# Reassigning PSUM banks in the preparation phase of a GNN residual-layernorm kernel, with a bank argument for the warm-up matmuls

A Trainium2 kernel in raw Bass, reviewed for correctness before it was run.

## The reference

~~~python
import numpy as np
import jax
import jax.numpy as jnp
def _softmax(x, axis=-1):
    return jax.nn.softmax(x, axis=axis)
def _gelu(x):
    return jax.nn.gelu(x, approximate=True)
def _silu(x):
    return jax.nn.silu(x)
def _sigmoid(x):
    return jax.nn.sigmoid(x)
def _layernorm(x, axis=-1, eps=1e-05):
    m = jnp.mean(x, axis=axis, keepdims=True)
    v = jnp.var(x, axis=axis, keepdims=True)
    return (x - m) / jnp.sqrt(v + eps)
def _scatter_add(tgt, idx, src, axis=0):
    return tgt.at[idx].add(src)
def _segment_sum(src, seg, n):
    return jax.ops.segment_sum(src, seg, n)
kernel_name = 'mk_gnn_resnorm_d1_gnn_r32_854637'
def setup_inputs(seed: int=0):
    np.random.seed(seed)
    _w = jnp.asarray
    def _rec_inputs():
        import jax
        import jax.numpy as jnp
        _gk = jax.random.key(seed)
        x = -0.000202 + 1 * jax.random.normal(jax.random.fold_in(_gk, 1), (50000, 128), jnp.float32)
        src = jax.random.randint(jax.random.fold_in(_gk, 2), (25000,), 0, 50000, jnp.int32)
        dst = jax.random.randint(jax.random.fold_in(_gk, 3), (25000,), 0, 50000, jnp.int32)
        _o = jnp.argsort(dst, stable=True)
        src = src[_o]
        dst = dst[_o]
        edge_attr_128 = -5.16925e-05 + 1.00005 * jax.random.normal(jax.random.fold_in(_gk, 11), (25000, 128), jnp.float32)
        return (x, src, dst, edge_attr_128)
    x, src, dst, edge_attr_128 = _rec_inputs()
    def _L0_gnn_setup():
        import jax, jax.numpy as jnp
        import numpy as np
        N_NODES = 50000
        N_EDGES = 25000
        D = 128
        key = jax.random.key(seed)
        ks = jax.random.split(key, 6)
        node_feat = jax.random.normal(ks[0], (N_NODES, D), dtype=jnp.float32)
        edge_index = jax.random.randint(ks[1], (2, N_EDGES), 0, N_NODES, dtype=jnp.int64)
        edge_attr = jax.random.normal(ks[2], (N_EDGES, D), dtype=jnp.float32)
        W1 = jax.random.normal(ks[3], (D, 2 * D), dtype=jnp.float32) * (1.0 / np.sqrt(D))
        b1 = jnp.zeros((2 * D,), dtype=jnp.float32)
        W2 = jax.random.normal(ks[4], (2 * D, D), dtype=jnp.float32) * (1.0 / np.sqrt(2 * D))
        b2 = jnp.zeros((D,), dtype=jnp.float32)
        return {'node_feat': node_feat, 'edge_index': edge_index, 'edge_attr': edge_attr, 'W1': W1, 'b1': b1, 'W2': W2, 'b2': b2}
    _L0_gnn_all = _L0_gnn_setup()
    _L0_gnn_in = {k: v for k, v in _L0_gnn_all.items() if k in ('W1', 'b1', 'W2', 'b2')}
    del _L0_gnn_all
    return {'x': x, 'src': src, 'dst': dst, 'edge_attr_128': edge_attr_128, 'L0_gnn_W1': _L0_gnn_in['W1'], 'L0_gnn_b1': _L0_gnn_in['b1'], 'L0_gnn_W2': _L0_gnn_in['W2'], 'L0_gnn_b2': _L0_gnn_in['b2']}
def reference(x, src, dst, edge_attr_128, L0_gnn_W1, L0_gnn_b1, L0_gnn_W2, L0_gnn_b2):
    import jax
    import jax.numpy as jnp
    def _L0_gnn_ref(node_feat, edge_index, edge_attr, W1, b1, W2, b2):
        import jax, jax.numpy as jnp
        import numpy as np
        N_NODES = 50000
        N_EDGES = 25000
        D = 128
        src = edge_index[0]
        dst = edge_index[1]
        msg = jax.nn.relu(node_feat[src] + edge_attr)
        agg = jax.ops.segment_sum(msg, dst, num_segments=node_feat.shape[0])
        h = node_feat + agg
        h = jax.nn.relu(h @ W1 + b1) @ W2 + b2
        return jax.nn.relu(h)
    edge_index = jnp.stack([src, dst])
    x = _layernorm(x + _L0_gnn_ref(x, edge_index, edge_attr_128, L0_gnn_W1, L0_gnn_b1, L0_gnn_W2, L0_gnn_b2), axis=-1)
    return x
_drawn_inputs = setup_inputs
def setup_inputs(seed=0):
    import zlib
    import numpy as np
    out = dict(_drawn_inputs(seed))
    spreads = {'L0_gnn_b1': (0.0, 0.1), 'L0_gnn_b2': (0.0, 0.1)}
    factors = {}
    for name, (base, spread) in spreads.items():
        noise = np.random.default_rng([zlib.crc32(name.encode()), seed]).standard_normal(out[name].shape)
        drawn = base * np.exp(spread * noise) if base else spread * noise
        out[name] = jnp.asarray(drawn.astype(out[name].dtype))
    for name, factor in factors.items():
        out[name] = (out[name] * factor).astype(out[name].dtype)
    return out
~~~

## The kernel before

This version failed with a data race:

~~~text
PsumBankConflict: PSUM bank conflict (core 0): DVE READ(prep_ps0) and the earlier PE WRITE(prep_ps0) both use PSUM bank 5, partitions 0-31, and nothing orders them: the earlier instruction is PE instruction #3 and engine DVE is only synchronized with PE instructions through #1. Two engines may not access one 2048-byte PSUM bank within the same 32-partition quadrant at the same time, reads included and whether or not their bytes overlap (here partitions 0-97 on PE and 0-97 on DVE): the bank is one single-ported RAM per partition and the hardware does not arbitrate. On trn2 the NEFF runs to completion and NRT reports TRAINIUM_NC_ERROR_TYPE_PSUM_COLLISION (NRT_EXEC_COMPLETED_WITH_ERR, code 1004), a colliding read can return corrupted data and a colliding Activation or DVE write is mostly dropped; measured for every pairing of a PE write, an Activation read or write and a DVE read or write in one block, clean across quadrants and across banks. Order the two with a semaphore wait, or put them on different banks. (neuron-cc's scheduler fences such pairs, in a pass concourse does not run; Tile serializes the accesses to each PSUM bank.)
Prior Instruction I-252 :  PE Matmult wait:S[row_holds_ready]>=3 out=[dt.float32@prep_ps0_set+256:[[512, 98], [1, 201]]] in=[dt.float32@dst_rows_f_set:[[202, 125], [1, 201]], dt.float32@row_holds_set+196:[[392, 125], [1, 98]]] start_tensor_calc=True stop_tensor_calc=True tile_size=(128, 128) tile_position=(0, 0)  update:S[row_found]++1
[cut]
~~~

Parts that the change does not touch are left out, as marked.

~~~python
import concourse.bass as bass
from concourse import mybir
from contextlib import ExitStack
FP32 = mybir.dt.float32
FP32R = mybir.dt.float32r
INT32 = mybir.dt.int32
ALU = mybir.AluOpType
ACT = mybir.ActivationFunctionType
AX_X = mybir.AxisListType.X
LN_EPS = 1e-5
T = 4
G = 128 * T
P0 = [0, 44, 86, 128]
K = len(P0) - 1
WP = max(P0[k + 1] - P0[k] for k in range(K))
EW = 128
ROWS = 125
FAR = float(1 << 20)
EB, XB, ZB, YB, SB = 6, 6, 6, 4, 4
X_FIRST, X_AHEAD = 3, 5
SEL_FIRST = 1
WARM_UP, WARM_UP_MAIN = 3, 2
GATHER_AHEAD = 3
EA_FIRST, EA_AHEAD = 1, 5
def rows(dram, g, c):
    base = c["LAST_BASE"] if g == c["GROUPS"] - 1 else g * G
    return dram[bass.ds(base, G), :].rearrange("(p t) d -> p t d", t=T)
def window_starts(nc, g, c):
    _, starts = nc.values_load_multi_w_load_instructions(
        c["starts_row"][0:1, bass.ds(g, 1), 0:K].rearrange("a g k -> a (g k)"), engines=(mybir.EngineType.SP,),
        min_val=0, max_val=c["LAST_WINDOW"])
    return starts
def start_x(sp, x, g, slot, c):
    sp.dma_start(c["x_sb"][:, slot, :, :], rows(x, g, c)).then_inc(c["x_loaded"][slot], 16)
def start_edge_attr(sp, edge_attr, starts, slot, c):
    for k in range(K):
        sp.dma_start(c["pre_msg"][:, slot, k, :], edge_attr[bass.ds(starts[k], EW), :]).then_inc(c["ea_loaded"][slot], 16)
def start_gather(nc, x, g, k, c):
    nc.gpsimd.indirect_dma_start(
        out=c["x_src"][:, g % EB, k, :], out_offset=None, in_=x,
        in_offset=bass.IndirectOffsetOnAxis(ap=c["src_of"][:, g, k:k + 1], axis=0)).then_inc(c["xsrc_loaded"][g % EB], 16)
def select(nc, g, c):
    nc.vector.tensor_tensor(c["sel"][:, g % EB, :, :], c["node_in_range"][:, :, :].to_broadcast([128, K, T * WP]),
                            c["dst_of"][:, g:g + 1, :].rearrange("p a k -> p k a").to_broadcast([128, K, T * WP]),
                            ALU.is_equal).then_inc(c["sel_ready"], 1)
def keep_warm(nc, times, c):
    out = c["prep_ps"][0][:, 0:2 * 128]
    for _ in range(times):
        nc.tensor.matmul(out, c["w1_sb"][:, 0:128], c["w2_sb"][:, :, :].rearrange("p h n -> p (h n)"), start=True, stop=True)
def prepare(nc, x, edge_attr, dst, pairs, w1, b1, w2, b2, c, sb, sem):
    edges, = dst.shape
    ROW = edges // ROWS
    GROUPS, LAST_BASE, LAST_WINDOW, HC = c["GROUPS"], c["LAST_BASE"], c["LAST_WINDOW"], c["HC"]
    assert ROWS * ROW == edges and max(ROWS, GROUPS) <= 128
    ident, eps_col, b2_sb, node_in_range = c["ident"], c["eps_col"], c["b2_sb"], c["node_in_range"]
    prep_ps = c["prep_ps"]
    window_ps = [c["h2_ps"][0], c["h2_ps"][1], c["h1T_ps"][0]]
    found_ps = [prep_ps[0][0:GROUPS, 0:ROW + 1], prep_ps[1][0:GROUPS, 0:ROW + 1],
                prep_ps[0][0:GROUPS, 256:256 + ROW + 1], prep_ps[1][0:GROUPS, 256:256 + ROW + 1]]
    sums_ps = c["h1T_ps"][1].rearrange("p t n -> p (t n)")[0:1, 0:2]
    starts_ps = c["h1T_ps"][1].rearrange("p t n -> p (t n)")[0:1, 2:2 + K * GROUPS]
    ones_col = sb("ones_col", [128, 1])
    last_window = sb("last_window", [GROUPS, 1])
    row_of = sb("row_of", [ROWS, 1])
    lowest = sb("lowest", [ROWS, 1])
    highest = sb("highest", [ROWS, 1])
    first_of = sb("first_of", [ROWS, 1])
    next_of = sb("next_of", [ROWS, 1])
    dst_rows = sb("dst_rows", [ROWS, ROW], INT32)
    dst_next = sb("dst_next", [ROWS, 1], INT32)
    dst_rows_f = sb("dst_rows_f", [ROWS, ROW + 2])
    unsorted = sb("unsorted", [ROWS, ROW])
    node_row = sb("node_row", [ROWS, K + 1, GROUPS])
    row_before = sb("row_before", [ROWS, K + 1, GROUPS])
    row_holds = sb("row_holds", [ROWS, K + 1, GROUPS])
    range_node = sb("range_node", [GROUPS, K + 1])
    before_in_row = sb("before_in_row", [GROUPS, K + 1, ROW])
    in_row = sb("in_row", [GROUPS, K + 1])
    edge_start = sb("edge_start", [GROUPS, K + 1])
    window_start = sb("window_start", [GROUPS, K])
    window_start_i = sb("window_start_i", [GROUPS, K], INT32)
    window = sb("window", [GROUPS, K, EW, 2])
    window_dst = sb("window_dst", [GROUPS, K, EW])
    too_many = sb("too_many", [GROUPS, K])
    violations = sb("violations", [128, 2])
    general_f = sb("general_f", [1, 1])
    table_mark = sb("table_mark", [128, 1])
    dst_loaded = sem("dst_loaded")
    next_loaded = sem("next_loaded")
    weights_loaded = sem("weights_loaded")
    pool_consts = sem("pool_consts")
    ident_ready = sem("ident_ready")
    vec = sem("vec")
    eps_ready = sem("eps_ready")
    dst_f_ready = sem("dst_f_ready")
    row_of_ready = sem("row_of_ready")
    row_holds_ready = sem("row_holds_ready")
    row_found = sem("row_found")
    start_ready = sem("start_ready")
    starts_ready = sem("starts_ready")
    starts_summed = sem("starts_summed")
    starts_row_ready = sem("starts_row_ready")
    window_loaded = [sem(f"window_loaded{k}") for k in range(K)]
    window_dst_ready = sem("window_dst_ready")
    src_T_ready = sem("src_T_ready")
    dst_T_ready = sem("dst_T_ready")
    src_of_ready = sem("src_of_ready")
    flags_ready = sem("flags_ready")
    flags_summed = sem("flags_summed")
    with nc.Block() as block:
        @block.sync
        def _(sp):
            sp.dma_start(dst_rows[:, :], dst.rearrange("(r e) -> r e", e=ROW)).then_inc(dst_loaded, 16)
            sp.dma_start(c["w1_sb"][:, :], w1).then_inc(weights_loaded, 16)
            sp.dma_start(c["w2_sb"][:, :, :], w2.rearrange("(c p) n -> p c n", p=128)).then_inc(weights_loaded, 16)
            for h in range(HC):
                sp.dma_start(c["b1_sb"][:, h:h + 1], b1[h * 128:(h + 1) * 128].rearrange("(p a) -> p a", a=1)).then_inc(weights_loaded, 16)
            sp.dma_start(b2_sb[:, 0, :], b2.rearrange("(a n) -> a n", a=1).to_broadcast([128, b2.shape[0]])).then_inc(weights_loaded, 16)
            for g in range(X_FIRST):
                start_x(sp, x, g, g, c)
            sp.wait_ge(starts_row_ready, 1)
            for g in range(EA_FIRST):
                start_edge_attr(sp, edge_attr, window_starts(nc, g, c), g, c)
            sp.wait_ge(weights_loaded, 16 * (3 + HC))
        @block.gpsimd
        def _(pool):
            nc.gpsimd.iota(row_of[:, :], pattern=[[0, 1]], base=0, channel_multiplier=1,
                           allow_small_or_imprecise_dtypes=True).then_inc(pool_consts, 1)
            nc.gpsimd.iota(node_row[:, :, :], pattern=[[0, K + 1], [G, GROUPS]], base=0, channel_multiplier=0,
                           allow_small_or_imprecise_dtypes=True).then_inc(pool_consts, 1)
            nc.gpsimd.iota(range_node[:, :], pattern=[[0, K + 1]], base=0, channel_multiplier=G,
                           allow_small_or_imprecise_dtypes=True).then_inc(pool_consts, 1)
            nc.gpsimd.memset(ident[:, :], 0.0).then_inc(pool_consts, 1)
            pool.wait_ge(pool_consts, 4)
            nc.gpsimd.affine_select(out=ident[:, :], in_=ident[:, :], compare_op=ALU.not_equal, fill=1.0,
                                    base=0, pattern=[[-1, 128]], channel_multiplier=1).then_inc(ident_ready, 1)
            nc.gpsimd.iota(node_in_range[:, 0, :].rearrange("p (t q) -> p t q", t=T), pattern=[[1, T], [T, WP]], base=0,
                           channel_multiplier=0, allow_small_or_imprecise_dtypes=True).then_inc(pool_consts, 1)
            for k in range(K):
                pool.wait_ge(start_ready, k + 1)
                nc.gpsimd.indirect_dma_start(
                    out=window[:, k, :, :].rearrange("g e a -> g (e a)"), out_offset=None, in_=pairs,
                    in_offset=bass.IndirectOffsetOnAxis(ap=window_start_i[:, k:k + 1], axis=0)).then_inc(window_loaded[k], 16)
            for k in range(K):
                pool.wait_ge(src_of_ready, k + 1)
                start_gather(nc, x, 0, k, c)
        @block.vector
        def _(dve):
            chain = [0]
            def link(ins):
                chain[0] += 1
                ins.then_inc(vec, 1)
                dve.wait_ge(vec, chain[0])
            nc.vector.memset(eps_col[:, :], LN_EPS).then_inc(eps_ready, 1)
            nc.vector.memset(ones_col[:, :], 1.0)
            nc.vector.memset(violations[:, :], 0.0)
            nc.vector.memset(last_window[:, :], float(LAST_WINDOW))
            dve.wait_ge(pool_consts, 1)
            nc.vector.tensor_scalar(lowest[:, :], row_of[:, :], FAR, -1.0, ALU.mult, ALU.add)
            nc.vector.tensor_scalar(highest[:, :], row_of[:, :], -(ROWS - 1.5), FAR, ALU.add, ALU.mult)
            nc.vector.tensor_scalar(dst_rows_f[:, 0:1], row_of[:, :], float(ROW), None, ALU.mult).then_inc(row_of_ready, 1)
            dve.wait_ge(pool_consts, 2)
            for k in range(K + 1):
                nc.vector.tensor_scalar(node_row[:, k, :], node_row[:, k, :], float(LAST_BASE), float(T * P0[k]), ALU.min, ALU.add)
            dve.wait_ge(pool_consts, 3)
            for k in range(K + 1):
                last = nc.vector.tensor_scalar(range_node[:, k:k + 1], range_node[:, k:k + 1], float(LAST_BASE), float(T * P0[k]),
                                               ALU.min, ALU.add)
            link(last)
            dve.wait_ge(dst_loaded, 16)
            nc.vector.tensor_tensor(first_of[:, :], dst_rows[:, 0:1], lowest[:, :], ALU.min)
            dve.wait_ge(next_loaded, 32)
            link(nc.vector.tensor_tensor(next_of[:, :], dst_next[:, :], highest[:, :], ALU.max))
            for ks in (slice(0, 1), slice(1, K + 1)):
                link(nc.vector.tensor_scalar(row_before[:, ks, :], node_row[:, ks, :], first_of[:, 0:1], None, ALU.is_gt))
                for k in range(K + 1)[ks]:
                    nc.vector.scalar_tensor_tensor(row_holds[:, k, :], node_row[:, k, :], next_of[:, 0:1], row_before[:, k, :],
                                                   ALU.is_le, ALU.mult).then_inc(row_holds_ready, 1)
            for k in range(K + 1):
                dve.wait_ge(row_found, k + 1)
                link(nc.vector.tensor_scalar(before_in_row[:, k, :], found_ps[k][:, 1:ROW + 1], range_node[:, k:k + 1], None,
                                             ALU.is_lt, ALU.add, accum_out=in_row[:, k:k + 1]))
                if k < K:
                    nc.vector.scalar_tensor_tensor(window_start_i[:, k:k + 1], found_ps[k][:, 0:1], in_row[:, k:k + 1],
                                                   last_window[:, :], ALU.add, ALU.min).then_inc(start_ready, 1)
                last = nc.vector.tensor_tensor(edge_start[:, k:k + 1], found_ps[k][:, 0:1], in_row[:, k:k + 1], ALU.add)
                if k == K - 1:
                    link(last)
                    nc.vector.tensor_scalar(window_start[:, :], edge_start[:, 0:K], float(LAST_WINDOW), None,
                                            ALU.min).then_inc(starts_ready, 1)
            link(last)
            link(nc.vector.tensor_tensor(too_many[:, :], edge_start[:, 1:K + 1], window_start[:, :], ALU.subtract))
            link(nc.vector.tensor_scalar(too_many[:, :], too_many[:, :], float(EW), None, ALU.is_gt))
            nc.vector.reduce_max(violations[0:GROUPS, 1:2], too_many[:, :], AX_X)
            dve.wait_ge(starts_summed, 1)
            nc.vector.tensor_copy(c["starts_row"][:, :, 0:K].rearrange("a g k -> a k g"),
                                  starts_ps.rearrange("a (k g) -> a k g", k=K)).then_inc(starts_row_ready, 1)
            def window_nodes(k):
                dve.wait_ge(window_loaded[k], 16)
                nc.vector.tensor_scalar(window_dst[:, k, :], window[:, k, :, 1], range_node[:, k:k + 1], None,
                                        ALU.subtract).then_inc(window_dst_ready, 1)
            def source_nodes(k):
                dve.wait_ge(src_T_ready, k + 1)
                nc.vector.tensor_copy(c["src_of"][:, :, k], window_ps[k][:, 0, 0:GROUPS]).then_inc(src_of_ready, 1)
            def target_nodes(k):
                dve.wait_ge(dst_T_ready, k + 1)
                return nc.vector.tensor_copy(c["dst_of"][:, :, k], window_ps[k][:, 1, 0:GROUPS])
            window_nodes(0)
            source_nodes(0)
            dve.wait_ge(dst_f_ready, 1)
            link(nc.vector.tensor_copy(dst_rows_f[:, ROW + 1:ROW + 2], dst_next[:, :]))
            link(nc.vector.tensor_tensor(unsorted[:, :], dst_rows_f[:, 1:ROW + 1], dst_rows_f[:, 2:ROW + 2], ALU.is_gt))
            window_nodes(1)
            source_nodes(1)
            nc.vector.reduce_max(violations[0:ROWS, 0:1], unsorted[:, :], AX_X).then_inc(flags_ready, 1)
            target_nodes(0)
            window_nodes(2)
            source_nodes(2)
            target_nodes(1)
            link(target_nodes(2))
            dve.wait_ge(flags_summed, 1)
            link(nc.vector.reduce_max(general_f[:, :], sums_ps, AX_X))
            nc.vector.tensor_copy(c["general"][:, :], general_f[:, :])
            dve.wait_ge(pool_consts, 5)
            for g in range(SEL_FIRST):
                select(nc, g, c)
        @block.scalar
        def _(act):
            act.dma_start(dst_next[0:ROWS - 1, :], bass.AP(dst.tensor, ROW, [[ROW, ROWS - 1], [1, 1]]),
                          allow_slow_non_contiguous=True).then_inc(next_loaded, 16)
            act.dma_start(dst_next[ROWS - 1:ROWS, :], dst[edges - 1:edges].rearrange("(a e) -> a e", a=1)).then_inc(next_loaded, 16)
            act.wait_ge(eps_ready, 1)
            nc.scalar.activation(table_mark[:, :], eps_col[:, :], ACT.Sqrt)
            act.wait_ge(dst_loaded, 16)
            nc.scalar.activation(dst_rows_f[:, 1:ROW + 1], dst_rows[:, :], ACT.Copy).then_inc(dst_f_ready, 1)
        @block.tensor
        def _(pe):
            pe.wait_ge(dst_f_ready, 1)
            pe.wait_ge(row_of_ready, 1)
            for k in range(K + 1):
                pe.wait_ge(row_holds_ready, k + 1)
                nc.tensor.matmul(found_ps[k], row_holds[:, k, :], dst_rows_f[:, 0:ROW + 1], start=True, stop=True).then_inc(row_found, 1)
            pe.wait_ge(ident_ready, 1)
            pe.wait_ge(starts_ready, 1)
            for k in range(K):
                last = nc.tensor.matmul(starts_ps[:, k * GROUPS:(k + 1) * GROUPS], window_start[:, k:k + 1],
                                        ident[0:GROUPS, 0:GROUPS], start=True, stop=True)
            last.then_inc(starts_summed, 1)
            for k in range(K):
                pe.wait_ge(window_loaded[k], 16)
                nc.tensor.transpose(window_ps[k][:, 0, 0:GROUPS], window[:, k, :, 0], ident[0:GROUPS, 0:GROUPS]).then_inc(src_T_ready, 1)
                pe.wait_ge(window_dst_ready, k + 1)
                nc.tensor.transpose(window_ps[k][:, 1, 0:GROUPS], window_dst[:, k, :], ident[0:GROUPS, 0:GROUPS]).then_inc(dst_T_ready, 1)
            pe.wait_ge(flags_ready, 1)
            nc.tensor.matmul(sums_ps, ones_col[:, :], violations[:, :], start=True, stop=True).then_inc(flags_summed, 1)
            pe.wait_ge(weights_loaded, 16 * (3 + HC))
            keep_warm(nc, WARM_UP, c)
def main_path(nc, x, edge_attr, out, c, sb, sem):
    D = x.shape[1]
    GROUPS, LAST_BASE, LAST_WINDOW, HC = c["GROUPS"], c["LAST_BASE"], c["LAST_WINDOW"], c["HC"]
    ident, eps_col, b2_sb, node_in_range = c["ident"], c["eps_col"], c["b2_sb"], c["node_in_range"]
    w1_sb, b1_sb, w2_sb = c["w1_sb"], c["b1_sb"], c["w2_sb"]
    src_of, dst_of = c["src_of"], c["dst_of"]
    hT_ps, h1T_ps, h2_ps = c["hT_ps"], c["h1T_ps"], c["h2_ps"]
    x_sb, pre_msg, x_loaded, ea_loaded = c["x_sb"], c["pre_msg"], c["x_loaded"], c["ea_loaded"]
    x_src, sel = c["x_src"], c["sel"]
    msg_hi = sb("msg_hi", [128, EB, K, D], FP32R)
    msg_lo = sb("msg_lo", [128, EB, K, D], FP32R)
    hT = sb("hT", [128, T, 128])
    h1T = sb("h1T", [128, HC, T, 128])
    h2 = sb("h2", [128, 2, T, D])
    z = sb("z", [128, ZB, T, D])
    y = sb("y", [128, YB, T, D])
    stats = sb("stats", [128, SB, T, 6])
    mean_var = sb("mean_var", [128, SB, T, 2])
    std = sb("std", [128, SB, T])
    rstd = sb("rstd", [128, SB, T])
    shift = sb("shift", [128, SB, T])
    xsrc_loaded, sel_ready = c["xsrc_loaded"], c["sel_ready"]
    out_stored = [sem(f"out_stored{u}") for u in range(YB)]
    sum_ready = sem("sum_ready")
    msg_hi_ready = sem("msg_hi_ready")
    msg_lo_ready = sem("msg_lo_ready")
    hT_summed = sem("hT_summed")
    hT_copied = sem("hT_copied")
    h1_summed = sem("h1_summed")
    h1_ready = sem("h1_ready")
    h2_summed = sem("h2_summed")
    h2_ready = sem("h2_ready")
    z_ready = sem("z_ready")
    stats_ready = sem("stats_ready")
    var_ready = sem("var_ready")
    std_ready = sem("std_ready")
    rstd_ready = sem("rstd_ready")
    shift_ready = sem("shift_ready")
    y_ready = sem("y_ready")
    y_pool_ready = sem("y_pool_ready")
    last_h2_summed = sem("last_h2_summed")
    last_h2_ready = sem("last_h2_ready")
    last_z_ready = sem("last_z_ready")
    last_stats_ready = sem("last_stats_ready")
    last_var_ready = sem("last_var_ready")
    last_std_ready = sem("last_std_ready")
    last_rstd_ready = sem("last_rstd_ready")
    last_shift_ready = sem("last_shift_ready")
    last_y_ready = sem("last_y_ready")
    last_y_dve_ready = sem("last_y_dve_ready")
    last_stored = sem("last_stored")
    LAST = GROUPS - 1
    HALVES = [(0, 1), (2, 3)]
    DONE = LAST * G - LAST_BASE
    def inside(g):
        return 0 <= g < GROUPS
    with nc.Block() as block:
        @block.sync
        def _(sp):
            def load_x(g):
                if g >= XB:
                    sp.wait_ge(z_ready, g - XB + 1)
                start_x(sp, x, g, g % XB, c)
            def load_ea(g):
                starts = window_starts(nc, g, c)
                if g >= EB:
                    sp.wait_ge(msg_lo_ready, g - EB + 1)
                start_edge_attr(sp, edge_attr, starts, g % EB, c)
            def store(g):
                if g < LAST - 2:
                    sp.wait_ge(y_ready, g + 1)
# ... lines 329 to 373 left out
        def _(dve):
# ... lines 375 to 383 left out
            def add_bias(g):
                dve.wait_ge(h2_summed, g + 1)
                nc.vector.tensor_tensor(h2[:, g % 2, :, :], h2_ps[g % 2][:, :, :], b2_sb[:, :, :].to_broadcast([128, T, D]),
                                        ALU.add).then_inc(h2_ready, 1)
            def add_x(g):
# ... lines 389 to 410 left out
            def last_half(a):
                t0, t1 = HALVES[a][0], HALVES[a][1] + 1
                dve.wait_ge(last_h2_summed, t1)
                nc.vector.tensor_tensor(h2[:, LAST % 2, t0:t1, :], h2_ps[LAST % 2][:, t0:t1, :],
                                        b2_sb[:, :, :].to_broadcast([128, t1 - t0, D]), ALU.add).then_inc(last_h2_ready, 1)
                dve.wait_ge(last_h2_ready, a + 1)
# ... lines 417 to 472 left out
        def _(act):
# ... lines 474 to 476 left out
            def copy_hT(g):
                act.wait_ge(hT_summed, g + 1)
                nc.scalar.activation(hT[:, :, :], hT_ps[:, :, :], ACT.Copy).then_inc(hT_copied, 1)
            def hidden(g):
                for h in range(HC):
                    act.wait_ge(h1_summed, g * HC + h + 1)
                    nc.scalar.activation(h1T[:, h, :, :], h1T_ps[h][:, :, :], ACT.Relu, bias=b1_sb[:, h:h + 1]).then_inc(h1_ready, 1)
            def deviation(g):
                act.wait_ge(var_ready, g + 1)
                nc.scalar.activation(std[:, g % SB, :], mean_var[:, g % SB, :, 1], ACT.Sqrt, bias=eps_col[:, :]).then_inc(std_ready, 1)
            def normalize(g, t):
                if t == 0:
                    act.wait_ge(shift_ready, g + 1)
                    if g >= YB:
                        act.wait_ge(out_stored[g % YB], (g // YB) * 16)
                return nc.scalar.activation(y[:, g % YB, t, :], z[:, g % ZB, t, :], ACT.Identity,
                                            bias=shift[:, g % SB, t:t + 1], scale=rstd[:, g % SB, t:t + 1])
            def last_deviation(a):
                t0, t1 = HALVES[a][0], HALVES[a][1] + 1
                act.wait_ge(last_var_ready, a + 1)
                nc.scalar.activation(std[:, LAST % SB, t0:t1], mean_var[:, LAST % SB, t0:t1, 1], ACT.Sqrt,
                                     bias=eps_col[:, :]).then_inc(last_std_ready, 1)
            def last_normalize(t):
                nc.scalar.activation(y[:, LAST % YB, t, :], z[:, LAST % ZB, t, :], ACT.Identity,
                                     bias=shift[:, LAST % SB, t:t + 1], scale=rstd[:, LAST % SB, t:t + 1]).then_inc(last_y_ready, 1)
            high_part(0)
            copy_hT(0)
            high_part(1)
            for g in range(LAST):
                hidden(g)
                if inside(g - 2):
                    deviation(g - 2)
                if inside(g + 1):
                    copy_hT(g + 1)
                for t in range(T):
                    if inside(g - 3):
                        last = normalize(g - 3, t)
                    if t == 1 and inside(g + 2):
                        high_part(g + 2)
                if inside(g - 3):
                    last.then_inc(y_ready, 1)
            deviation(LAST - 2)
            hidden(LAST)
            for t in range(T):
                if t == 2:
                    deviation(LAST - 1)
                last = normalize(LAST - 3, t)
            last.then_inc(y_ready, 1)
            last_deviation(0)
            act.wait_ge(last_shift_ready, 1)
            act.wait_ge(out_stored[LAST % YB], (LAST // YB) * 16)
            last_normalize(0)
            last_normalize(1)
            last_deviation(1)
            act.wait_ge(last_shift_ready, 2)
            last_normalize(2)
        @block.tensor
        def _(pe):
            def sum_hT(g):
                pe.wait_ge(x_loaded[g % XB], (g // XB + 1) * 16)
                for t in range(T):
                    nc.tensor.matmul(hT_ps[:, t, :], x_sb[:, g % XB, t, :], ident[:, :], is_transpose=True,
                                     start=(t == 0), stop=False, skip_group_check=True)
                pe.wait_ge(sel_ready, g + 1)
                pe.wait_ge(msg_lo_ready, g + 1)
                for k in range(K):
                    p0, p1 = P0[k], P0[k + 1]
                    cols = sel[:, g % EB, k, :].rearrange("p (t q) -> p t q", t=T)[:, :, 0:p1 - p0]
                    for part in (msg_hi, msg_lo):
                        last = nc.tensor.matmul(hT_ps[:, :, p0:p1], part[:, g % EB, k, :], cols,
                                                start=False, stop=(k == K - 1), skip_group_check=True)
                last.then_inc(hT_summed, 1)
            keep_warm(nc, WARM_UP_MAIN, c)
            sum_hT(0)
            for g in range(GROUPS):
                pe.wait_ge(hT_copied, g + 1)
                for h in range(HC):
                    nc.tensor.matmul(h1T_ps[h][:, :, :], w1_sb[:, h * 128:(h + 1) * 128], hT[:, :, :],
                                     start=True, stop=True).then_inc(h1_summed, 1)
                if inside(g + 1):
                    sum_hT(g + 1)
                if inside(g - 2):
                    pe.wait_ge(h2_ready, g - 1)
                if g == LAST:
                    pe.wait_ge(h1_ready, GROUPS * HC)
                    for t in range(T):
                        for h in range(HC):
                            last = nc.tensor.matmul(h2_ps[g % 2][:, t, :], h1T[:, h, t, :], w2_sb[:, h, :],
                                                    start=(h == 0 and t == 0), stop=(h == HC - 1), skip_group_check=True)
                        last.then_inc(last_h2_summed, 1)
                    break
                for h in range(HC):
                    pe.wait_ge(h1_ready, g * HC + h + 1)
                    for t in range(T):
                        last = nc.tensor.matmul(h2_ps[g % 2][:, t, :], h1T[:, h, t, :], w2_sb[:, h, :],
                                                start=(h == 0 and t == 0), stop=(h == HC - 1), skip_group_check=True)
                last.then_inc(h2_summed, 1)
def general_path(nc, x, pairs, edge_attr, out, h_dram, c, sb, sem):
    nodes, D = x.shape
    edges = edge_attr.shape[0]
    HC = c["w2_sb"].shape[1]
    ET = 125
    NT = 125
    EDGE_TILES, NODE_TILES = edges // ET, nodes // NT
    assert EDGE_TILES * ET == edges and NODE_TILES * NT == nodes
    SKIP = float(1 << 20)
    src_dst = sb("g_src_dst", [ET, 2], INT32)
    src_col = src_dst[:, 0:1]
    dst_col = src_dst[:, 1:2]
    dst_col_f = sb("g_dst_col_f", [ET, 1])
    ea = sb("g_ea", [ET, D])
    xsrc = sb("g_xsrc", [ET, D])
    pre_msg = sb("g_pre_msg", [ET, D])
    msg = sb("g_msg", [ET, D])
    pool_mark = sb("g_pool_mark", [1, 2])
    before = sb("g_before", [ET, ET])
    same = sb("g_same", [ET, ET])
    same_before = sb("g_same_before", [ET, ET])
    repeats = sb("g_repeats", [ET, 1])
    target_f = sb("g_target_f", [ET, 1])
    target = sb("g_target", [ET, 1], INT32)
    h_old = sb("g_h_old", [ET, D])
    h_new = sb("g_h_new", [ET, D])
    x_sb = sb("g_x", [NT, D])
    h_sb = sb("g_h", [NT, D])
    hT = sb("g_hT", [D, NT])
    h1T = sb("g_h1T", [128, HC, NT])
    h2 = sb("g_h2", [NT, D])
    z = sb("g_z", [NT, D])
    stats = sb("g_stats", [NT, 6])
    mean_var = sb("g_mean_var", [NT, 2])
    std = sb("g_std", [NT, 1])
    rstd = sb("g_rstd", [NT, 1])
    y = sb("g_y", [NT, D])
    copied = sem("g_copied")
    marks = sem("g_marks")
    before_ready = sem("g_before_ready")
    edges_loaded = sem("g_edges_loaded")
    xsrc_loaded = sem("g_xsrc_loaded")
    h_old_loaded = sem("g_h_old_loaded")
    dst_f_ready = sem("g_dst_f_ready")
    dst_row_ready = sem("g_dst_row_ready")
    same_ready = sem("g_same_ready")
    repeats_ready = sem("g_repeats_ready")
# ... lines 621 to 641 left out
    stored = sem("g_stored")
    dst_row_ps, msg_ps = c["prep_ps"]
    hT_ps, (h1_ps, h2_ps) = c["hT_ps"], c["h1T_ps"]
    with nc.Block() as block:
        @block.sync
# ... lines 647 to 694 left out
        def _(dve):
# ... lines 696 to 718 left out
            with dve.Fori(0, NODE_TILES) as i:
                n = i + 1
                dve.wait_ge(tile_loaded, n * 32)
                dve.wait_ge(h2_summed, n)
                nc.vector.tensor_tensor(h2[:, :], h2_ps[0:NT, 0, :], c["b2_sb"][0:NT, 0, :], ALU.add).then_inc(h2_ready, 1)
                dve.wait_ge(h2_ready, n)
                nc.vector.scalar_tensor_tensor(z[:, :], h2[:, :], 0.0, x_sb[:, :], ALU.max, ALU.add).then_inc(z_ready, 1)
# ... lines 726 to 735 left out
        def _(act):
            with act.Fori(0, NODE_TILES) as i:
                n = i + 1
                act.wait_ge(hT_ready, n)
                nc.scalar.activation(hT[:, :], hT_ps[:, 0, 0:NT], ACT.Copy).then_inc(hT_copied, 1)
                act.wait_ge(h1_summed, n)
                for k in range(HC):
# ... lines 743 to 745 left out
                nc.scalar.activation(std[:, :], mean_var[:, 1:2], ACT.Sqrt, bias=c["eps_col"][0:NT, :]).then_inc(std_ready, 1)
        @block.tensor
        def _(pe):
            with pe.Fori(0, EDGE_TILES) as i:
                n = i + 1
                pe.wait_ge(dst_f_ready, n)
                nc.tensor.matmul(dst_row_ps[0:ET, 0:ET], dst_col_f[:, 0:1].to_broadcast([ET, ET]), c["ident"][0:ET, 0:ET],
                                 start=True, stop=True).then_inc(dst_row_ready, 1)
                pe.wait_ge(same_ready, n)
                pe.wait_ge(msg_ready, n)
                nc.tensor.matmul(msg_ps[0:ET, 0:D], same[:, :], msg[:, :], start=True, stop=True).then_inc(msg_summed, 1)
            with pe.Fori(0, NODE_TILES) as i:
                n = i + 1
                pe.wait_ge(tile_loaded, n * 32)
                nc.tensor.transpose(hT_ps[:, 0, 0:NT], h_sb[:, :], c["ident"][0:NT, 0:NT]).then_inc(hT_ready, 1)
                pe.wait_ge(hT_copied, n)
                for k in range(HC):
                    last = nc.tensor.matmul(h1_ps[:, k, 0:NT], c["w1_sb"][:, k * 128:(k + 1) * 128], hT[:, :], start=True, stop=True)
                last.then_inc(h1_summed, 1)
                pe.wait_ge(h1_ready, n)
                for k in range(HC):
                    last = nc.tensor.matmul(h2_ps[0:NT, 0, :], h1T[:, k, :], c["w2_sb"][:, k, :], start=(k == 0), stop=(k == HC - 1))
                last.then_inc(h2_summed, 1)
def gnn_resnorm_kernel(nc, x, dst, pairs, edge_attr, w1, b1, w2, b2, out, h_dram):
# ... lines 770 to 772 left out
    HC = hidden // 128
    GROUPS = -(-nodes // G)
    assert D == 128 and HC * 128 == hidden
    ctx = ExitStack()
    with ctx:
        def sb(name, shape, dt=FP32):
            return ctx.enter_context(nc.sbuf_tensor(name, shape, dt))
        def pb(name, shape, dt=FP32):
            return ctx.enter_context(nc.psum_tensor(name, shape, dt))
        def sem(name):
            return ctx.enter_context(nc.semaphore(name))
        c = dict(
            GROUPS=GROUPS, LAST_BASE=nodes - G, LAST_WINDOW=edges - EW, HC=HC,
            ident=sb("ident", [128, 128]),
            eps_col=sb("eps_col", [128, 1]),
            w1_sb=sb("w1_sb", [128, hidden]),
            b1_sb=sb("b1_sb", [128, HC]),
            w2_sb=sb("w2_sb", [128, HC, D]),
            b2_sb=sb("b2_sb", [128, 1, D]),
            node_in_range=sb("node_in_range", [128, 1, T * WP]),
            src_of=sb("src_of", [128, GROUPS, K], INT32),
            dst_of=sb("dst_of", [128, GROUPS, K]),
            starts_row=sb("starts_row", [1, GROUPS, 4], INT32),
            general=sb("general", [1, 1], INT32),
# ... lines 797 to 803 left out
            x_loaded=[sem(f"x_loaded{u}") for u in range(XB)],
            hT_ps=pb("hT_ps", [128, T, 128]),
            h1T_ps=[pb(f"h1T_ps{h}", [128, T, 128]) for h in range(HC)],
            h2_ps=[pb(f"h2_ps{i}", [128, T, D]) for i in range(2)],
            prep_ps=[pb(f"prep_ps{i}", [128, 512]) for i in range(2)],
        )
        prepare(nc, x, edge_attr, dst, pairs, w1, b1, w2, b2, c, sb, sem)
# ... lines 811 to 815 left out
def kernel(**inputs):
# ... lines 817 to 832 left out
    for name, a in laid.items():
        a = _np.ascontiguousarray(a)
        arrays[f"in_{name}_dram"] = a
        args.append(nc.dram_tensor(f"in_{name}_dram", a.shape, _mybir.dt.from_np(a.dtype), kind="ExternalInput").ap())
    shape = inputs["x"].shape
    out = nc.dram_tensor("out_dram", shape, _mybir.dt.float32, kind="ExternalOutput").ap()
    h_dram = nc.dram_tensor("h_dram", shape, _mybir.dt.float32, kind="Internal").ap()
    gnn_resnorm_kernel(nc, *args, out, h_dram)
    r = _run(nc, [arrays], core_ids=[0])
    return r.results[0]["out_dram"]
~~~

## The change

The preparation phase shares one-bank PSUM tensors with the main path, and the tensor engine fills some of them while the vector engine empties others. The change gives each of the four row-search products its own bank. It also splits the source and target transposes of each window across different banks, and places the window starts and the violation sums in a bank whose earlier contents have been consumed. `keep_warm` now takes its bank as an argument, so that the warm-up matmuls stay clear of a bank the vector engine is still reading.

~~~diff
--- before.py
+++ after.py
@@ -42,24 +42,26 @@
 def select(nc, g, c):
     nc.vector.tensor_tensor(c["sel"][:, g % EB, :, :], c["node_in_range"][:, :, :].to_broadcast([128, K, T * WP]),
                             c["dst_of"][:, g:g + 1, :].rearrange("p a k -> p k a").to_broadcast([128, K, T * WP]),
                             ALU.is_equal).then_inc(c["sel_ready"], 1)
-def keep_warm(nc, times, c):
-    out = c["prep_ps"][0][:, 0:2 * 128]
+def keep_warm(nc, times, bank, c):
     for _ in range(times):
-        nc.tensor.matmul(out, c["w1_sb"][:, 0:128], c["w2_sb"][:, :, :].rearrange("p h n -> p (h n)"), start=True, stop=True)
+        nc.tensor.matmul(bank[:, 0:2 * 128], c["w1_sb"][:, 0:128], c["w2_sb"][:, :, :].rearrange("p h n -> p (h n)"), start=True, stop=True)
 def prepare(nc, x, edge_attr, dst, pairs, w1, b1, w2, b2, c, sb, sem):
     edges, = dst.shape
     ROW = edges // ROWS
     GROUPS, LAST_BASE, LAST_WINDOW, HC = c["GROUPS"], c["LAST_BASE"], c["LAST_WINDOW"], c["HC"]
     assert ROWS * ROW == edges and max(ROWS, GROUPS) <= 128
     ident, eps_col, b2_sb, node_in_range = c["ident"], c["eps_col"], c["b2_sb"], c["node_in_range"]
     prep_ps = c["prep_ps"]
-    window_ps = [c["h2_ps"][0], c["h2_ps"][1], c["h1T_ps"][0]]
-    found_ps = [prep_ps[0][0:GROUPS, 0:ROW + 1], prep_ps[1][0:GROUPS, 0:ROW + 1],
-                prep_ps[0][0:GROUPS, 256:256 + ROW + 1], prep_ps[1][0:GROUPS, 256:256 + ROW + 1]]
-    sums_ps = c["h1T_ps"][1].rearrange("p t n -> p (t n)")[0:1, 0:2]
-    starts_ps = c["h1T_ps"][1].rearrange("p t n -> p (t n)")[0:1, 2:2 + K * GROUPS]
+    flat_hT = c["hT_ps"].rearrange("p t n -> p (t n)")
+    flat_h1T = [ps.rearrange("p t n -> p (t n)") for ps in c["h1T_ps"]]
+    flat_h2 = [ps.rearrange("p t n -> p (t n)") for ps in c["h2_ps"]]
+    found_ps = [ps[0:GROUPS, 0:ROW + 1] for ps in (prep_ps[0], prep_ps[1], flat_h1T[1], flat_hT)]
+    starts_ps = prep_ps[0][0:1, 0:K * GROUPS]
+    sums_ps = prep_ps[0][0:1, K * GROUPS:K * GROUPS + 2]
+    src_ps = [ps[:, 0:GROUPS] for ps in (flat_h2[0], flat_h2[1], flat_h1T[0])]
+    dst_ps = [ps[:, 0:GROUPS] for ps in (flat_h1T[1], flat_hT, prep_ps[1])]
     ones_col = sb("ones_col", [128, 1])
     last_window = sb("last_window", [GROUPS, 1])
     row_of = sb("row_of", [ROWS, 1])
     lowest = sb("lowest", [ROWS, 1])
@@ -200,12 +202,12 @@
                 nc.vector.tensor_scalar(window_dst[:, k, :], window[:, k, :, 1], range_node[:, k:k + 1], None,
                                         ALU.subtract).then_inc(window_dst_ready, 1)
             def source_nodes(k):
                 dve.wait_ge(src_T_ready, k + 1)
-                nc.vector.tensor_copy(c["src_of"][:, :, k], window_ps[k][:, 0, 0:GROUPS]).then_inc(src_of_ready, 1)
+                nc.vector.tensor_copy(c["src_of"][:, :, k], src_ps[k]).then_inc(src_of_ready, 1)
             def target_nodes(k):
                 dve.wait_ge(dst_T_ready, k + 1)
-                return nc.vector.tensor_copy(c["dst_of"][:, :, k], window_ps[k][:, 1, 0:GROUPS])
+                return nc.vector.tensor_copy(c["dst_of"][:, :, k], dst_ps[k])
             window_nodes(0)
             source_nodes(0)
             dve.wait_ge(dst_f_ready, 1)
             link(nc.vector.tensor_copy(dst_rows_f[:, ROW + 1:ROW + 2], dst_next[:, :]))
@@ -247,15 +249,15 @@
                                         ident[0:GROUPS, 0:GROUPS], start=True, stop=True)
             last.then_inc(starts_summed, 1)
             for k in range(K):
                 pe.wait_ge(window_loaded[k], 16)
-                nc.tensor.transpose(window_ps[k][:, 0, 0:GROUPS], window[:, k, :, 0], ident[0:GROUPS, 0:GROUPS]).then_inc(src_T_ready, 1)
+                nc.tensor.transpose(src_ps[k], window[:, k, :, 0], ident[0:GROUPS, 0:GROUPS]).then_inc(src_T_ready, 1)
                 pe.wait_ge(window_dst_ready, k + 1)
-                nc.tensor.transpose(window_ps[k][:, 1, 0:GROUPS], window_dst[:, k, :], ident[0:GROUPS, 0:GROUPS]).then_inc(dst_T_ready, 1)
+                nc.tensor.transpose(dst_ps[k], window_dst[:, k, :], ident[0:GROUPS, 0:GROUPS]).then_inc(dst_T_ready, 1)
             pe.wait_ge(flags_ready, 1)
             nc.tensor.matmul(sums_ps, ones_col[:, :], violations[:, :], start=True, stop=True).then_inc(flags_summed, 1)
             pe.wait_ge(weights_loaded, 16 * (3 + HC))
-            keep_warm(nc, WARM_UP, c)
+            keep_warm(nc, WARM_UP, flat_h2[0], c)
 def main_path(nc, x, edge_attr, out, c, sb, sem):
     D = x.shape[1]
     GROUPS, LAST_BASE, LAST_WINDOW, HC = c["GROUPS"], c["LAST_BASE"], c["LAST_WINDOW"], c["HC"]
     ident, eps_col, b2_sb, node_in_range = c["ident"], c["eps_col"], c["b2_sb"], c["node_in_range"]
@@ -545,9 +547,9 @@
                     for part in (msg_hi, msg_lo):
                         last = nc.tensor.matmul(hT_ps[:, :, p0:p1], part[:, g % EB, k, :], cols,
                                                 start=False, stop=(k == K - 1), skip_group_check=True)
                 last.then_inc(hT_summed, 1)
-            keep_warm(nc, WARM_UP_MAIN, c)
+            keep_warm(nc, WARM_UP_MAIN, c["prep_ps"][0], c)
             sum_hT(0)
             for g in range(GROUPS):
                 pe.wait_ge(hT_copied, g + 1)
                 for h in range(HC):
~~~

## The check

The check is the build for the chip, then a run in the instruction-level simulator with its race detector on. The run must end, and the outputs must be finite and agree with the reference within bounds. The ways it can end:

A. it passes
B. a data race: two accesses to the same memory (SBUF, PSUM or DRAM) that nothing orders, a PSUM bank conflict among them
C. a semaphore race: a wait that different increments can meet, or an increment or clear that is not ordered with a wait and can change what the wait sees
D. deadlock or hang: instructions wait on each other for ever, whether the build finds the cycle, the simulator stops, or the run times out
E. NaN or inf turns up in an output or on the way
F. wrong values: finite, but they differ from the reference by more than the check allows
G. a read of memory that was never written or still holds another tile's data, or an access out of bounds
H. the build refuses the kernel: no space, an operand or instruction that the hardware rules do not allow, or a check of the builder such as low-precision accumulation
I. the chip stops the program with an error

## The review, before the run

**Bank map.** Each PSUM tensor is one 2 KiB bank: hT, h1T0, h1T1, h2_0, h2_1, prep0, prep1, so seven of eight. Sizes are GROUPS = 98, ROW = 200, K = 3, LAST = 97.

**Preparation, bank by bank**
- `found_ps` uses prep0, prep1, h1T1 and hT. The four products no longer share a bank, so the DVE read behind `dve.wait_ge(row_found, k + 1)` cannot meet the next PE write. The reported conflict is closed.
- `starts_ps` rewrites prep0 after `pe.wait_ge(starts_ready, 1)`. That increment follows every DVE read of `found_ps[0..2]`. Safe.
- `src_ps` uses h2_0, h2_1 and h1T0, which have no earlier user. Safe.
- `dst_ps[0]` (h1T1), `dst_ps[1]` (hT) and `dst_ps[2]` (prep1) wait for `window_dst_ready` of 1, 2 and 3. These come from `window_nodes`, after all `found_ps` reads. Safe.
- `src_ps[k]` and `dst_ps[k]` are now different banks, so `source_nodes(k)` no longer meets the second transpose.
- `sums_ps` (prep0, columns 294–295) waits for `flags_ready`, which follows the DVE copy of `starts_ps`. Safe.
- The prepare warm-up writes h2_0. Its reader `source_nodes(0)` precedes `flags_ready`. The unfinished DVE reads are on hT, prep0 and prep1. Safe.
- `starts_ps` has 3 × 98 = 294 columns, all written. `start=True` clears bits rather than data, so the three matmuls keep each other's results.

**Crossing into `main_path`.** The main warm-up writes prep0 and `sum_hT(0)` writes hT, both before any wait on DVE. Only the end of the `Block` orders them after the DVE reads of sums and `dst_ps[1]`. The kernel already needs a barrier there, because `general` is copied without an increment. Probably safe.

**Main path, steady state**
- hT: `hT_copied >= g + 1` precedes `sum_hT(g + 1)`. Safe.
- h1T: the `h1_ready` waits in trip g−1 precede the writes in trip g. Safe.
- h2: `pe.wait_ge(h2_ready, g - 1)` covers `add_bias(g - 2)` on the same bank. Safe.

**Main path, last group: least trust.** PE writes all four `t` slices of `h2_ps[g % 2][:, t, :]` with g = 97, so all of them go into h2_1. It executes `last.then_inc(last_h2_summed, 1)` after each slice, and nothing makes it pause between slices.

`last_half(0)` has t0 = 0 and t1 = 2. It runs `dve.wait_ge(last_h2_summed, t1)` and then reads `h2_ps[LAST % 2][:, t0:t1, :]`. That wait orders DVE only after the matmuls of t = 0 and 1. The four matmuls of t = 2 and 3 write the same bank on all 128 partitions, and no wait orders them against this read in either direction.

The bytes are disjoint, but that does not help. The Trainium skill, "PSUM — Partial Sum Buffer", says two engines collide on a bank and 32-partition quadrant whatever columns they touch. The earlier report was of the same kind: columns 0–200 against 256–456 of prep0. The change leaves this place alone.

The omitted DVE lines could save it only by waiting for all four increments before `last_half(0)`. That would defeat the purpose of the halves. `last_half(1)` waits for 4 and is safe. A repair would put the second half in a free bank, such as prep0, or wait for 4 in both halves.

**Other risks.** Shapes match the old ones: the same `rearrange` was already used on `h1T_ps[1]`, and transposes are still [98, 128] to [128, 98]. Semaphore counts are unchanged. Numerics are untouched. `general_path` should not run, since `dst` is sorted and each node range's edges should fit in its window of `EW` = 128.

Chances: A 7, B 86, C 1, D 1, E 1, F 1, G 1, H 1, I 1.

Forecast: B.

## The result

The version failed with a data race.

~~~text
PsumBankConflict: PSUM bank conflict (core 0): DVE READ(h2_ps1) and the earlier PE WRITE(h2_ps1) both use PSUM bank 4, partitions 0-31, and nothing orders them: the earlier instruction is PE instruction #1979 and engine DVE is only synchronized with PE instructions through #1975. Two engines may not access one 2048-byte PSUM bank within the same 32-partition quadrant at the same time, reads included and whether or not their bytes overlap (here partitions 0-127 on PE and 0-127 on DVE): the bank is one single-ported RAM per partition and the hardware does not arbitrate. On trn2 the NEFF runs to completion and NRT reports TRAINIUM_NC_ERROR_TYPE_PSUM_COLLISION (NRT_EXEC_COMPLETED_WITH_ERR, code 1004), a colliding read can return corrupted data and a colliding Activation or DVE write is mostly dropped; measured for every pairing of a PE write, an Activation read or write and a DVE read or write in one block, clean across quadrants and across banks. Order the two with a semaphore wait, or put them on different banks. (neuron-cc's scheduler fences such pairs, in a pass concourse does not run; Tile serializes the accesses to each PSUM bank.)
Prior Instruction I-12609 :  PE Matmult out=[dt.float32@h2_ps1_set+384:[[512, 128], [1, 128]]] in=[dt.float32@w2_sb_set+128:[[256, 128], [1, 128]], dt.float32@h1T_set+896:[[1024, 128], [1, 128]]] start_tensor_calc=False stop_tensor_calc=True tile_size=(128, 128) tile_position=(0, 0)  update:S[last_h2_summed]++1
Current Instruction I-8373 : DVE TensorTensor wait:S[last_h2_summed]>=2 out=[dt.float32@h2_set+512:[[1024, 128], [1, 256]]] in=[dt.float32@h2_ps1_set:[[512, 128], [1, 256]], dt.float32@b2_sb_set:[[128, 128], [0, 2], [1, 128]]] op=AluOpType.add  update:S[last_h2_ready]++1
~~~

## The repair

A later version passed the same check. Against the failing version:

~~~diff
--- before.py
+++ after.py
@@ -406,20 +406,20 @@
             def reciprocal(g):
                 dve.wait_ge(std_ready, g + 1)
                 nc.vector.reciprocal(rstd[:, g % SB, :], std[:, g % SB, :]).then_inc(rstd_ready, 1)
             def shifts(g):
                 dve.wait_ge(rstd_ready, g + 1)
                 nc.vector.scalar_tensor_tensor(shift[:, g % SB, :], mean_var[:, g % SB, :, 0], -1.0, rstd[:, g % SB, :],
                                                ALU.mult, ALU.mult).then_inc(shift_ready, 1)
             def last_half(a):
                 t0, t1 = HALVES[a][0], HALVES[a][1] + 1
-                dve.wait_ge(last_h2_summed, t1)
-                nc.vector.tensor_tensor(h2[:, LAST % 2, t0:t1, :], h2_ps[LAST % 2][:, t0:t1, :],
+                dve.wait_ge(last_h2_summed, a + 1)
+                nc.vector.tensor_tensor(h2[:, LAST % 2, t0:t1, :], h2_ps[(LAST + a) % 2][:, t0:t1, :],
                                         b2_sb[:, :, :].to_broadcast([128, t1 - t0, D]), ALU.add).then_inc(last_h2_ready, 1)
                 dve.wait_ge(last_h2_ready, a + 1)
                 nc.vector.scalar_tensor_tensor(z[:, LAST % ZB, t0:t1, :], h2[:, LAST % 2, t0:t1, :], 0.0,
                                                x_sb[:, LAST % XB, t0:t1, :], ALU.max, ALU.add).then_inc(last_z_ready, 1)
             def last_variance(a):
                 dve.wait_ge(last_z_ready, a + 1)
                 for t in HALVES[a]:
                     last = nc.vector.bn_stats(stats[:, LAST % SB, t, :], z[:, LAST % ZB, t, :])
                 last.then_inc(last_stats_ready, 1)
@@ -555,22 +555,25 @@
                 for h in range(HC):
                     nc.tensor.matmul(h1T_ps[h][:, :, :], w1_sb[:, h * 128:(h + 1) * 128], hT[:, :, :],
                                      start=True, stop=True).then_inc(h1_summed, 1)
                 if inside(g + 1):
                     sum_hT(g + 1)
                 if inside(g - 2):
                     pe.wait_ge(h2_ready, g - 1)
                 if g == LAST:
                     pe.wait_ge(h1_ready, GROUPS * HC)
-                    for t in range(T):
-                        for h in range(HC):
-                            last = nc.tensor.matmul(h2_ps[g % 2][:, t, :], h1T[:, h, t, :], w2_sb[:, h, :],
-                                                    start=(h == 0 and t == 0), stop=(h == HC - 1), skip_group_check=True)
+                    for a, half in enumerate(HALVES):
+                        if a == 1:
+                            pe.wait_ge(h2_ready, LAST)
+                        for t in half:
+                            for h in range(HC):
+                                last = nc.tensor.matmul(h2_ps[(g + a) % 2][:, t, :], h1T[:, h, t, :], w2_sb[:, h, :],
+                                                        start=(h == 0 and t == half[0]), stop=(h == HC - 1), skip_group_check=True)
                         last.then_inc(last_h2_summed, 1)
                     break
                 for h in range(HC):
                     pe.wait_ge(h1_ready, g * HC + h + 1)
                     for t in range(T):
                         last = nc.tensor.matmul(h2_ps[g % 2][:, t, :], h1T[:, h, t, :], w2_sb[:, h, :],
                                                 start=(h == 0 and t == 0), stop=(h == HC - 1), skip_group_check=True)
                 last.then_inc(h2_summed, 1)
 def general_path(nc, x, pairs, edge_attr, out, h_dram, c, sb, sem):
~~~

## Which parts matter

Each of these was run through the same check:

- only the part of the repair at lines 415 to 416 (from `dve.wait_ge(last_h2_summed, t1)`) of the failing version: failed with a data race, as before
- only the part of the repair at lines 564 to 567 (from `for t in range(T):`) of the failing version: deadlocked ("DeadlockException: Deadlock detected! / simulate(): machine quiescent with 15 timeline(s) still parked — deadlock: /   core 0 I-12619: parked on SemWait { wait: SyncWait { sync_type: semaphore, id: 97, ant_name: Some("barrier_Pool_Activation_PE_DVE_SP_release"), wait_mode: sem_ge_imm, wait_value: Some(1), wait_reg: None }, receive_overhead_ns: 12 }")

## Why

**The fault.** In trip g = LAST = 97 the tensor engine puts all four `t` slices into one bank. The line is `last = nc.tensor.matmul(h2_ps[g % 2][:, t, :], h1T[:, h, t, :], w2_sb[:, h, :],`, and 97 % 2 = 1 selects `h2_ps1`. After each slice it runs `last.then_inc(last_h2_summed, 1)` and goes on without a wait.

On the vector engine, `last_half(0)` has t0 = 0 and t1 = 2. It executes `dve.wait_ge(last_h2_summed, t1)` and reads `h2_ps[LAST % 2][:, t0:t1, :]`. That wait is met after slices 0 and 1. Slices 2 and 3 are written to the same bank on the same partitions, and nothing orders them against the read.

**How the message comes about.** The last group has 4 × 2 = 8 matmuls into `h2_ps`. The named write goes to `h2_ps1_set+384`, which is t = 3. Its operands are `w2_sb_set+128` (h = 1) and `h1T_set+896` (512 + 384: h = 1, t = 3), so it is the eighth.

The DVE instruction waits for `S[last_h2_summed]>=2`. The second increment sits on t = 1, h = 1, the fourth matmul. The gap from #1975 to #1979 is four, which matches. The read covers columns 0–255 and the write columns 384–511. The bytes are disjoint, and the bank rule ignores that.

**Relation to the change.** The change does not touch these lines. It removed the conflict on `prep_ps0`, and the run then reached the last group, where the older fault showed.

**The repair.** It has two halves that depend on each other.

- PE writes half `a` to `h2_ps[(g + a) % 2]`, so slices 0–1 stay in `h2_ps1` and slices 2–3 go to `h2_ps0`. After the first increment PE writes nothing more to `h2_ps1`.
- `pe.wait_ge(h2_ready, LAST)` protects `h2_ps0`. The earlier wait in that trip, `pe.wait_ge(h2_ready, g - 1)`, asks for 96 and covers `add_bias(95)` on `h2_ps1`. `add_bias(96)` reads `h2_ps0` and makes the 97th increment.
- `start=(h == 0 and t == half[0])` clears the written bits of the second bank. Without it, slices 2 and 3 would add to group 96's sums.
- PE now increments once per half, so DVE waits for `a + 1` and reads `h2_ps[(LAST + a) % 2]`.

This is a cure: the overlap of the two halves is kept, and the accesses that overlap are in different banks.

**Runs of parts.** The DVE lines alone failed with a data race as before: PE still wrote every slice to `h2_ps1`. The PE lines alone deadlocked. PE then makes two increments in all, while the old `last_half(1)` waits for t1 = 4, which can never come. In PE code order the second increment also stands behind `pe.wait_ge(h2_ready, LAST)`. If the DVE order placed `last_half(0)` before `add_bias(96)`, DVE would already stop at its wait for 2. The left-out lines decide that. The parked instruction printed waits on a five-engine barrier and does not name the first stuck wait.

A smaller repair would be to wait for T = 4 in both halves, giving up the overlap (not run).

## On a chip

It can do harm: the Trainium skill's page "PSUM — Partial Sum Buffer" says that a PE write and a VectorE read of one bank and quadrant at the same time raise `PSUM_COLLISION` (status 1004) and mostly give the reader wrong data, even at disjoint columns. Whether the two really overlap in a given run depends on timing that nothing shown measures. The code lets PE go straight on to slices 2 and 3 while DVE reads.

## The review in hindsight

The review was right, and the deciding step was "That wait orders DVE only after the matmuls of t = 0 and 1." It took the bank index (97 % 2 = 1) and the increment count, and saw four matmuls left unordered in the bank being read. It also refused the argument from disjoint columns, using the earlier report as precedent.

One side check was incomplete. "The unfinished DVE reads are on hT, prep0 and prep1" leaves out `source_nodes(2)` on h1T0, which stands after `window_nodes(2)` in the DVE code and is covered by no wait of PE before the warm-up. (`target_nodes(0)` on h1T1 stands before `window_nodes(2)`, whose increment PE awaits before its last transpose.) The conclusion holds, since h1T0 is not h2_0, where the warm-up writes.

## What to carry to other kernels

When a result is handed over in pieces, check that the producer's later pieces go to another PSUM bank than the piece being read, or are ordered with the read by a wait: disjoint columns of one bank still conflict within a 32-partition quadrant. After repairing one bank conflict, go through every other pair of engines that touch one PSUM bank in the kernel, ScalarE included, for an untouched conflict may stand behind the one reported, as here. When the split changes, move bank, start flag, increments and waits together: here one side alone still raced and the other side alone deadlocked.
